# A change to a kernel

A Trainium2 kernel in raw Bass. Each change is traced through the code before it is run; then its result is given, and at the end why.

## The inputs

From the reference program:

~~~python
kernel_name = 'mk_flamingo_gated_d1_seqx_r2_b094e6'
~~~

The reference program's inputs, by name, type and shape:

~~~text
x: float32 [2, 1024, 2048]
ctx_4096: float32 [2, 2048, 2048]
g_xattn: float32 [1]
g_ffn: float32 [1]
L0_xattn_x1_scale: float32 [1]
L0_xattn_x1_zp: float32 [1]
L0_xattn_x2_scale: float32 [1]
L0_xattn_x2_zp: float32 [1]
L0_ffn_W_up: float32 [2048, 2048]
L0_ffn_gate_w: float32 [4, 2048]
L0_ffn_expert_bias: float32 [4]
L0_ffn_lora_A: float32 [4, 8, 2048]
L0_ffn_lora_B: float32 [4, 2048, 8]
~~~

## The kernel

This version passes the check below. Parts that the changes do not touch are left out, as marked.

~~~python
import concourse.bass as bass
from concourse import mybir
from contextlib import ExitStack
F32, BF16, F16, I32 = mybir.dt.float32, mybir.dt.bfloat16, mybir.dt.float16, mybir.dt.int32
ALU = mybir.AluOpType
ACT = mybir.ActivationFunctionType
AX = mybir.AxisListType
P = 128
MAGIC = float(2 ** 23)
EPS = 1e-5
def build(nc, x, ctx, w, b_t, scal, out):
    ROWS, D = x.shape
    TILES = ROWS // P
    KT = D // P
    PER = TILES // 2
    NB = 512
    NCH = D // NB
    E, R = 4, 8
    EXT = E + E * R
    WC = D + EXT
    CUT = [0, 416, 832, 1248, 1666, WC]
    GROUP = 8
    XB = 3
    FIRST_SUM = 7
    YS = 2.0 ** 9
    WS = 2.0 ** 14
    UN = 1.0 / (YS * WS)
    x_t = x.rearrange("(t p) d -> t p d", p=P)
    c_t = ctx.rearrange("(n p) d -> n p d", p=P)
    w_t = w.rearrange("(n p) d -> n p d", p=P)
    o_t = out.rearrange("(t p) d -> t p d", p=P)
    NCTX = c_t.shape[0]
    h_t = nc.dram_tensor("h_scratch", (TILES, P, D), F32).ap()
    bst_d = nc.dram_tensor("b_stack_scratch", (P, 2 * D), BF16).ap()
    es = ExitStack()
    with es:
        def sb(name, shape, dt):
            return es.enter_context(nc.sbuf_tensor(name, shape, dt))
        def sem(name):
            return es.enter_context(nc.semaphore(name))
        ARENA = 2 * KT * WC
        SHIFT = ARENA - NCTX * D
        arena = sb("arena", [P, ARENA], F16)
        X = sb("rows", [P, XB, D], F32)
        T = sb("normed", [P, D], F32)
        HL = sb("halves", [P, 2, D], F16)
        YT = sb("rows_T", [P, 2, KT, 2, P], F16)
        S0 = sb("stage0", [P, WC], F32)
        S1 = sb("stage1", [P, WC], F32)
        q1 = HL[:, 0, :].bitcast(BF16)
        q1T = YT[:, 1].rearrange("p k h m -> p (k h m)").bitcast(BF16).rearrange(
            "p (b k m) -> p b k m", b=2, k=KT)
        S2 = YT[:, 0].rearrange("p k h m -> p (k h m)").bitcast(F32)
        stages = [S0[:, 0:D], S1[:, 0:D], S2]
        Bst = S1[:, :].bitcast(BF16)[:, 0:2 * D].rearrange("p (j n) -> p j n", j=2)
        arena_bf = arena[:, :].bitcast(BF16)
        def Q(n):
            if isinstance(n, int):
                return arena_bf[:, SHIFT + n * D:SHIFT + (n + 1) * D]
            return arena_bf[:, bass.ds(n * D + SHIFT, D)]
        def W(kt, half, a=0, b=WC):
            if isinstance(kt, int):
                return arena[:, (2 * kt + half) * WC + a:(2 * kt + half) * WC + b]
            return arena[:, bass.ds((kt * 2 + half) * WC + a, b - a)]
        tb = arena[:, ARENA - 12 * D // 1 // 2 * 2:].rearrange("p (a n) -> p a n", n=D)
        braw = arena[:, ARENA - 2 * D:].bitcast(F32)
        bres = arena[:, ARENA - 4 * D:ARENA - 2 * D].bitcast(F32)
        bA = arena_bf[:, ARENA - 6 * D:ARENA - 5 * D]
        bB = arena_bf[:, ARENA - 5 * D:ARENA - 4 * D]
        NS = 10
        sc = sb("scal", [P, NS], F32)
        dv = sb("derived", [P, 24], F32)
        idb = sb("ident_bf", [P, P], BF16)
        idh = sb("ident_h", [P, P], F16)
        d1 = sb("delta1_parts", [P, 3, P], BF16)
        bn = sb("bn", [P, 4, 6], F32)
        ln = sb("ln", [P, 12], F32)
        rsum = sb("rsum", [P, 2], F32)
        wsum = sb("wsum", [P, KT], F32)
        wp = sb("wpow", [P, KT], F32)
        wa = sb("wscale", [P, KT], F32)
        wc = sb("wback", [P, KT], F32)
        rt = sb("route", [P, 3, E], F32)
        prio = sb("prio", [P, E], F32)
        rm = sb("route_max", [P, 2], F32)
        z = sb("z", [P, 3, E * R], F32)
        zb = sb("z_stack", [P, 2, 4, E * R], BF16)
        zT = sb("z_stack_T", [P, 2, P], BF16)
        names = ("rs1 rs2 c1 c2 m1 m2 dl1 dl2 tx tf coef cd ce pm PM rPM sc2 gs dh dm ct ctb").split()
        V = {n: dv[:, i:i + 1] for i, n in enumerate(names)}
        s1, z1, s2, z2, gx, gf = (sc[:, i:i + 1] for i in range(6))
        bias_row = sc[:, 6:6 + E]
        mean, var = ln[:, 0:1], ln[:, 1:2]
        ve, sd, u, au, bu, rstd, nmr = (ln[:, i:i + 1] for i in range(2, 9))
        bank = [es.enter_context(nc.psum_tensor(f"bank{i}", [P, NB], F32)) for i in range(8)]
        TR = [bank[5][:, :], bank[6][:, :]]
        ZP = bank[7][:, 0:P].bitcast(BF16)
        ztr = ZP.rearrange("p (j m) -> p j m", j=2)
        s_scal = sem("scal_loaded"); s_braw = sem("b_loaded"); s_bst = sem("b_stack_parked")
        s_bback = sem("b_stack_loaded")
        s_x = sem("row_tile_loaded"); s_st = sem("row_tile_stored")
        s_c = [sem(f"ctx_loaded{i}") for i in range(3)]
        s_w0 = sem("w_loaded0"); s_w1 = sem("w_loaded1")
        s_id = sem("constants_made"); s_dv = sem("derived_step"); s_tanh = sem("tanh_done")
        s_pool = sem("pool_step")
        s_bn = sem("bn_done"); s_ag = sem("aggr_done"); s_ve = sem("var_eps"); s_sd = sem("sd_done")
        s_nt = sem("newton_step"); s_norm = sem("normed"); s_relu = sem("relu_done"); s_clip = sem("clipped")
        s_q1 = sem("q1_ready"); s_xp = sem("x_corrected"); s_rs = sem("row_term")
        s_tr = sem("transposed"); s_ev = sem("transposes_out")
        s_mm = sem("chunk_done"); s_epi = sem("chunk_out")
        s_cr = sem("ctx_relu"); s_cc = sem("ctx_clipped"); s_q2 = sem("ctx_ready")
        s_sum = sem("w_abs_sum"); s_wp = sem("w_pow"); s_wa = sem("w_scale"); s_hi = sem("w_high")
        s_lo = sem("w_ready"); s_fr = sem("ctx_tile_free")
        s_pm = sem("pow_max"); s_PM = sem("pow_max_all"); s_sc = sem("scales_ready")
        s_yh = sem("y_high"); s_yl = sem("y_low"); s_yt = sem("yT_group"); s_ye = sem("yT_out")
        s_m2 = sem("chunk2_done"); s_dl = sem("delta_done"); s_rt = sem("route_step"); s_zs = sem("z_stack_ready")
        s_zt = sem("z_transposed"); s_ze = sem("zT_ready"); s_e2 = sem("chunk2_out")
        block = es.enter_context(nc.Block())
        def Xt(t):
            return X[:, t % XB, :]
        def Xc(t, a, b):
            if isinstance(t, int):
                return X[:, t % XB, a:b]
            return X[:, t % XB, a:b]
        @block.sync
        def _(sp):
            def row(t, src):
                if not isinstance(t, int) or t >= XB:
                    sp.wait_ge(s_st, 16 * (t - XB + 1))
                if not isinstance(t, int) or t >= 1:
                    sp.wait_ge(s_x, 16 * t)
                sp.dma_start(Xt(t), src).then_inc(s_x, 16)
            def ctx_tile(n, i):
                if not isinstance(n, int) or n >= 3:
                    sp.wait_ge(s_q2, n - 2)
                sp.dma_start(stages[i], c_t[n]).then_inc(s_c[i], 16)
            def load_w(buf, n):
                sp.dma_start(buf[:, :], w_t[n]).then_inc(s_w0 if buf is S0 else s_w1, 16)
            sp.dma_start(sc[:, :], scal).then_inc(s_scal, 16)
            row(0, x_t[0])
            for i in range(3):
# ... lines 142 to 155 left out
            ctx_tile(31, 1)
            sp.wait_ge(s_q2, 31)
            load_w(S0, FIRST_SUM)
            row(7, x_t[7])
            with sp.Fori(0, 2) as g:
                for i in range(4):
                    if i == 0:
                        sp.wait_ge(s_q2, NCTX)
                    sp.wait_ge(s_sum, 4 * g + max(i, 1))
                    load_w(S0 if i % 2 else S1, g * 4 + i + FIRST_SUM + 1)
                row(g + 8, x_t[g + 8])
            sp.wait_ge(s_sum, 8)
            load_w(S1, 0)
            row(10, x_t[10])
            with sp.Fori(1, 6) as j:
                sp.wait_ge(s_lo, j)
                load_w(S1, j)
                row(j + 10, x_t[j + 10])
            sp.wait_ge(s_lo, 6)
            load_w(S1, 6)
            row(TILES, h_t[0])
            for n in range(FIRST_SUM, KT):
                sp.wait_ge(s_sum, 9)
                if n > FIRST_SUM:
                    sp.wait_ge(s_lo, n - 1)
                load_w(S0 if n % 2 else S1, n)
                if n == FIRST_SUM:
                    row(TILES + 1, h_t[1])
            sp.wait_ge(s_lo, 15)
            sp.wait_ge(s_bst, 16)
            sp.dma_start(Bst.rearrange("p j n -> p (j n)"), bst_d).then_inc(s_bback, 16)
            with sp.Fori(2, TILES) as s:
                row(s + TILES, h_t[s])
        @block.gpsimd
        def _(pool):
            for qd in range(4):
                pool.dma_start(braw[32 * qd:32 * qd + 32, :], b_t).then_inc(s_braw, 16)
            for m in (idb, idh):
                nc.gpsimd.memset(m[:, :], 0.0).then_inc(s_pool, 1)
            for e in range(E):
                nc.gpsimd.memset(prio[:, e:e + 1], float(E - e)).then_inc(s_id, 1)
            nc.gpsimd.memset(d1[:, :, :], 0.0).then_inc(s_id, 1)
            pool.wait_ge(s_pool, 2)
            for m in (idb, idh):
                nc.gpsimd.affine_select(out=m[:, :], in_=m[:, :], compare_op=ALU.not_equal, fill=1.0, base=0,
                                        pattern=[[-1, P]], channel_multiplier=1).then_inc(s_id, 1)
            pool.wait_ge(s_braw, 64)
            nc.gpsimd.tensor_copy(bA, braw).then_inc(s_pool, 1)
            pool.wait_ge(s_pool, 3)
            nc.gpsimd.tensor_tensor(bres, braw, bA, ALU.subtract).then_inc(s_pool, 1)
            pool.wait_ge(s_pool, 4)
            nc.gpsimd.tensor_copy(bB, bres).then_inc(s_pool, 1)
            pool.wait_ge(s_pool, 5)
            nc.gpsimd.tensor_tensor(bres, bres, bB, ALU.subtract).then_inc(s_pool, 1)
            pool.wait_ge(s_pool, 6)
            nc.gpsimd.tensor_copy(bA[32:64, :], bB[32:64, :]).then_inc(s_pool, 1)
            nc.gpsimd.tensor_copy(bA[96:128, :], bB[96:128, :]).then_inc(s_pool, 1)
            nc.gpsimd.tensor_copy(bB[0:32, :], bres[0:32, :]).then_inc(s_pool, 1)
            nc.gpsimd.tensor_copy(bB[64:96, :], bres[64:96, :]).then_inc(s_pool, 1)
            pool.wait_ge(s_pool, 8)
            nc.gpsimd.tensor_copy(bB[32:64, :], braw[32:64, :]).then_inc(s_pool, 1)
            pool.wait_ge(s_pool, 11)
            pool.dma_start(bst_d[:, 0:D], bA).then_inc(s_bst, 8 * 2)
            pool.wait_ge(s_bst, 16)
            pool.dma_start(bst_d[:, D:2 * D], bB).then_inc(s_bst, 16)
            pool.wait_ge(s_pm, 1)
            nc.gpsimd.partition_all_reduce(V["PM"], V["pm"], P, bass.bass_isa.ReduceOp.max).then_inc(s_PM, 1)
            pool.wait_ge(s_bst, 32)
        @block.scalar
        def _(act):
            A = nc.scalar.activation
            def sqrt(t):
                act.wait_ge(s_ve, t + 1)
                A(sd, ve, ACT.Sqrt).then_inc(s_sd, 1)
            def relu(t):
                act.wait_ge(s_norm, t + 1)
                A(T[:, :], T[:, :], ACT.Relu, bias=z1, scale=V["rs1"]).then_inc(s_relu, 1)
            def quant(t):
                act.wait_ge(s_clip, t + 1)
                if not isinstance(t, int) or t >= 1:
                    act.wait_ge(s_tr, 2 * t)
                    act.wait_ge(s_xp, t)
# ... lines 238 to 245 left out
            def store(t, dst):
                act.wait_ge(s_epi, NCH * (t + 1))
                if not isinstance(t, int) or t >= 1:
                    act.wait_ge(s_st, 16 * t)
                act.dma_start(dst, Xt(t)).then_inc(s_st, 16)
            def store2(s):
                act.wait_ge(s_e2, 5 * (s + 1))
                act.wait_ge(s_st, 16 * (s + TILES))
                act.dma_start(o_t[s], Xt(s + TILES)).then_inc(s_st, 16)
            def evac(t, g, par):
                act.wait_ge(s_tr, 2 * t + g + 1)
                if not isinstance(t, int) or t >= 2:
                    act.wait_ge(s_mm, NCH * (t - 1))
                A(q1T[:, par, GROUP * g:GROUP * (g + 1), :].rearrange("p k m -> p (k m)"),
                  TR[g].bitcast(BF16), ACT.Copy).then_inc(s_ev, 1)
            def ctx_relu(n, i, count):
                act.wait_ge(s_c[i], 16 * (count + 1))
                A(stages[i], stages[i], ACT.Relu, bias=z2, scale=V["rs2"]).then_inc(s_cr, 1)
            def abs_sum(n, buf, count, dst):
                act.wait_ge(s_w0 if buf is S0 else s_w1, 16 * count)
                A(dst, buf[:, :], ACT.Abs, accum_out=wsum[:, n:n + 1] if isinstance(n, int)
                  else wsum[:, bass.ds(n, 1)]).then_inc(s_sum, 1)
            def w_high(n, buf):
                act.wait_ge(s_wa, n + 1)
                A(W(n, 0), buf[:, :], ACT.Identity, scale=wa[:, n:n + 1] if isinstance(n, int)
                  else wa[:, bass.ds(n, 1)]).then_inc(s_hi, 1)
            def y_high(s):
                act.wait_ge(s_norm, s + TILES + 1)
                if isinstance(s, int) and s == 0:
                    act.wait_ge(s_tr, 2 * TILES)
                else:
                    act.wait_ge(s_yt, 4 * s)
                    act.wait_ge(s_yl, s)
                A(HL[:, 0, :], Xt(s + TILES), ACT.Identity, bias=nmr, scale=rstd).then_inc(s_yh, 1)
            def z_out(s):
                act.wait_ge(s_zt, s + 1)
                if not isinstance(s, int) or s >= 1:
                    act.wait_ge(s_dl, 5 * s)
                A(zT[:, :, :].rearrange("p j m -> p (j m)"), ZP, ACT.Copy).then_inc(s_ze, 1)
            act.wait_ge(s_scal, 16)
            A(V["tx"], gx, ACT.Tanh).then_inc(s_tanh, 1)
            A(V["tf"], gf, ACT.Tanh).then_inc(s_tanh, 1)
            flag2 = act.alloc_register("delta2_bits")
            act.wait_ge(s_id, 8 + E)
            act.reg_load(flag2, V["dl2"][0:1, :].bitcast(I32))
            sqrt(0); relu(0)
            ctx_relu(0, 0, 0)
            quant(0)
            for i in (1, 2):
                ctx_relu(i, i, 0)
            for g in range(2):
                evac(0, g, 0)
            with act.Fori(1, 3) as g:
                for i in range(3):
                    ctx_relu(g * 3 + i, i, g)
# ... lines 301 to 309 left out
            def period(j, par, extra_early, extra_late):
                sqrt(j + 1); relu(j + 1)
                extra_early()
                quant(j + 1)
                store(j - 1, h_t[j - 1])
                extra_late()
                for g in range(2):
                    evac(j + 1, g, par)
# ... lines 318 to 328 left out
            def slot_sum(n):
                act.wait_ge(s_mm, NCH * PER)
                abs_sum(n, S1, n + 5, arena[:, n * 2 * WC:(n + 1) * 2 * WC].bitcast(F32) if isinstance(n, int)
                        else arena[:, bass.ds(n * (2 * WC), 2 * WC)].bitcast(F32))
# ... lines 333 to 337 left out
            def slot(n):
                buf = S0 if n % 2 else S1
                act.wait_ge(s_w0 if n % 2 else s_w1, 16 * ((n - 7) // 2 + 6) if n % 2 else 16 * ((n - 8) // 2 + 12))
                need = -(-((n + 1) * 2 * WC - SHIFT) // D) - KT
                if need >= KT:
                    act.wait_ge(s_mm, NCH * TILES)
                elif need > 0:
                    act.wait_ge(s_fr, need)
                w_high(n, buf)
# ... lines 347 to 367 left out
        def _(dve):
            v = nc.vector
            steps = [0]
            def step(ins):
                steps[0] += 1
                ins.then_inc(s_dv, 1)
                dve.wait_ge(s_dv, steps[0])
            dve.wait_ge(s_scal, 16)
            step(v.reciprocal(V["rs1"], s1))
            step(v.reciprocal(V["rs2"], s2))
            for zz, c, m, dl in ((z1, "c1", "m1", "dl1"), (z2, "c2", "m2", "dl2")):
                step(v.tensor_scalar(V[c], zz, 0.0, 255.0, ALU.max, ALU.min))
                step(v.tensor_scalar(V[c], V[c], MAGIC, -MAGIC, ALU.add, ALU.add))
                step(v.tensor_scalar(V[m], V[c], -1.0, -MAGIC, ALU.mult, ALU.add))
                step(v.tensor_tensor(V[dl], zz, V[c], ALU.subtract))
            dve.wait_ge(s_tanh, 2)
            step(v.tensor_tensor(V["coef"], s1, s2, ALU.mult))
            step(v.tensor_tensor(V["coef"], V["coef"], V["tx"], ALU.mult))
            step(v.tensor_scalar(V["cd"], V["coef"], V["dl2"], -1.0, ALU.mult, ALU.mult))
            step(v.tensor_scalar(V["ce"], V["cd"], V["dl1"], -float(D), ALU.mult, ALU.mult))
            dve.wait_ge(s_id, 3 + E)
            step(v.tensor_scalar(V["ct"], V["dl1"], -1.0, None, ALU.mult))
            for i in range(3):
                step(v.tensor_scalar(d1[:, i, :], d1[:, i, :], V["ct"], None, ALU.add))
                if i < 2:
                    step(v.tensor_tensor(V["ct"], V["ct"], d1[:, i, 0:1], ALU.subtract))
            v.tensor_scalar(V["dh"], V["ct"], 1.0, None, ALU.mult).then_inc(s_id, 5)
            def stats(t, scaled):
                dve.wait_ge(s_x, 16 * (t + 1))
                for i in range(4):
                    v.bn_stats(bn[:, i, :], Xc(t, i * 512, (i + 1) * 512)).then_inc(s_bn, 1)
                if scaled and not (isinstance(t, int) and t == TILES):
                    dve.wait_ge(s_yh, t - TILES)
                dve.wait_ge(s_bn, 4 * (t + 1))
                v.memset(ln[:, 9:10], 0.0)
                v.bn_aggr(ln[:, 0:2], bn[:, :, :].rearrange("p a b -> p (a b)")).then_inc(s_ag, 1)
                dve.wait_ge(s_ag, t + 1)
                v.tensor_scalar(ve, var, EPS, None, ALU.add).then_inc(s_ve, 1)
                dve.wait_ge(s_sd, t + 1)
                k = 5 if scaled else 4
                base = 5 * (t - TILES) + 4 * TILES if scaled else 4 * t
                v.reciprocal(u, sd).then_inc(s_nt, 1)
                dve.wait_ge(s_nt, base + 1)
                v.scalar_tensor_tensor(out=au, in0=u, scalar=u, in1=ve, op0=ALU.mult, op1=ALU.mult).then_inc(s_nt, 1)
                dve.wait_ge(s_nt, base + 2)
                f = YS if scaled else 1.0
                v.tensor_scalar(bu, au, -0.5 * f, 1.5 * f, ALU.mult, ALU.add).then_inc(s_nt, 1)
                dve.wait_ge(s_nt, base + 3)
                v.tensor_tensor(rstd, u, bu, ALU.mult).then_inc(s_nt, 1)
                dve.wait_ge(s_nt, base + 4)
                if scaled:
                    v.scalar_tensor_tensor(out=nmr, in0=mean, scalar=-1.0, in1=rstd, op0=ALU.mult,
                                           op1=ALU.mult).then_inc(s_nt, 1)
                    dve.wait_ge(s_nt, base + 5)
                    if isinstance(t, int) and t == TILES:
                        dve.wait_ge(s_q1, TILES)
                    else:
                        dve.wait_ge(s_yl, t - TILES)
                elif not isinstance(t, int) or t >= 1:
                    dve.wait_ge(s_q1, t)
                v.tensor_scalar(T[:, :], Xt(t), mean, rstd, ALU.subtract, ALU.mult).then_inc(s_norm, 1)
            def clip(t):
                dve.wait_ge(s_relu, t + 1)
                v.tensor_scalar(T[:, :], T[:, :], 255.0, MAGIC, ALU.min, ALU.add).then_inc(s_clip, 1)
            def epi(t):
                dve.wait_ge(s_xp, t + 1)
                for n in range(NCH):
                    dve.wait_ge(s_mm, NCH * t + n + 1)
                    xs = Xc(t, n * NB, (n + 1) * NB)
                    v.scalar_tensor_tensor(out=xs, in0=bank[n][:, :], scalar=V["coef"], in1=xs,
                                           op0=ALU.mult, op1=ALU.add).then_inc(s_epi, 1)
            def ctx_quant(n, i):
                dve.wait_ge(s_cr, n + 1)
                v.tensor_scalar(stages[i], stages[i], 255.0, MAGIC, ALU.min, ALU.add).then_inc(s_cc, 1)
                dve.wait_ge(s_cc, n + 1)
                v.tensor_scalar(Q(n), stages[i], V["m2"], None, ALU.add).then_inc(s_q2, 1)
            def powers(a, b, sums, count):
                dve.wait_ge(s_sum, sums)
# ... lines 446 to 449 left out
                dve.wait_ge(s_wp, count * 4 + 1)
                v.tensor_scalar(pc.bitcast(I32), pc.bitcast(I32), 0x7F800000, None, ALU.bitwise_and).then_inc(s_wp, 1)
                dve.wait_ge(s_wp, count * 4 + 2)
                v.reciprocal(ac, pc).then_inc(s_wp, 1)
                dve.wait_ge(s_wp, count * 4 + 3)
                v.tensor_scalar(ac, ac, WS, None, ALU.mult).then_inc(s_wp, 1)
                dve.wait_ge(s_wp, count * 4 + 4)
            def w_low(n, buf):
                dve.wait_ge(s_hi, n + 1)
                v.scalar_tensor_tensor(out=W(n, 1), in0=buf[:, :],
                                       scalar=wa[:, n:n + 1] if isinstance(n, int) else wa[:, bass.ds(n, 1)],
                                       in1=W(n, 0), op0=ALU.mult, op1=ALU.subtract).then_inc(s_lo, 1)
            def y_low(s):
                dve.wait_ge(s_yh, s + 1)
                if not isinstance(s, int) or s >= 1:
                    dve.wait_ge(s_yt, 4 * s)
                v.tensor_tensor(HL[:, 1, :], T[:, :], HL[:, 0, :], ALU.subtract).then_inc(s_yl, 1)
            def yT_out(s, g, par):
                dve.wait_ge(s_yt, 4 * s + g + 1)
                src = TR[g % 2].bitcast(F16).rearrange("p (a m) -> p a m", a=4)
                dst = YT[:, par, 4 * g:4 * g + 4].rearrange("p k h m -> p k (h m)")
                back = wc[:, 4 * g:4 * g + 4].unsqueeze(2).to_broadcast([P, 4, 2 * P])
                v.tensor_tensor(dst, src, back, ALU.mult).then_inc(s_ye, 1)
            def route(s):
                base = 16 * s
                G = bank[0][:, 0:E]
                Z = bank[0][:, E:EXT]
                k = [0]
                def link(ins):
                    k[0] += 1
                    ins.then_inc(s_rt, 1)
                    dve.wait_ge(s_rt, base + k[0])
                dve.wait_ge(s_m2, 5 * s + 1)
                link(v.scalar_tensor_tensor(out=rt[:, 0, :], in0=G, scalar=V["sc2"], in1=bias_row,
                                            op0=ALU.mult, op1=ALU.add))
                link(v.tensor_reduce(rm[:, 0:1], rt[:, 0, :], AX.X, ALU.max))
                link(v.scalar_tensor_tensor(out=rt[:, 1, :], in0=rt[:, 0, :], scalar=rm[:, 0:1], in1=prio[:, :],
                                            op0=ALU.is_ge, op1=ALU.mult))
                link(v.tensor_reduce(rm[:, 1:2], rt[:, 1, :], AX.X, ALU.max))
                link(v.tensor_scalar(rt[:, 2, :], rt[:, 1, :], rm[:, 1:2], None, ALU.is_equal))
                z0 = z[:, 0, :]
                link(v.tensor_tensor(z0.rearrange("p (e r) -> p e r", e=E), Z.rearrange("p (e r) -> p e r", e=E),
                                     rt[:, 2, :].unsqueeze(2).to_broadcast([P, E, R]), ALU.mult))
                if not isinstance(s, int) or s >= 1:
                    dve.wait_ge(s_zt, s)
                link(v.tensor_copy(zb[:, 0, 0, :], z0))
                link(v.tensor_tensor(z[:, 1, :], z0, zb[:, 0, 0, :], ALU.subtract))
                link(v.tensor_copy(zb[:, 0, 2, :], z[:, 1, :]))
                link(v.tensor_tensor(z[:, 2, :], z[:, 1, :], zb[:, 0, 2, :], ALU.subtract))
                link(v.tensor_copy(zb[:, 0, 1, :], zb[:, 0, 0, :]))
                link(v.tensor_copy(zb[:, 0, 3, :], zb[:, 0, 2, :]))
                link(v.tensor_copy(zb[:, 1, 0, :], zb[:, 0, 0, :]))
                link(v.tensor_copy(zb[:, 1, 1, :], z[:, 2, :]))
                link(v.tensor_copy(zb[:, 1, 2, :], zb[:, 0, 2, :]))
                link(v.tensor_copy(zb[:, 1, 3, :], z[:, 2, :]))
                assert k[0] == 16
                dve.sem_inc(s_zs, 1)
            def epi2(s, c):
                a, b = max(CUT[c], EXT), CUT[c + 1]
                dve.wait_ge(s_dl, 5 * s + c + 1)
                xs = Xc(s + TILES, a - EXT, b - EXT)
                v.scalar_tensor_tensor(out=xs, in0=bank[c][:, a - CUT[c]:b - CUT[c]], scalar=V["gs"], in1=xs,
                                       op0=ALU.mult, op1=ALU.add).then_inc(s_e2, 1)
            stats(0, False)
            clip(0)
            for i in range(3):
                ctx_quant(i, i)
            with dve.Fori(1, 3) as g:
                for i in range(3):
                    ctx_quant(g * 3 + i, i)
            stats(1, False)
            for i in range(3):
                if i == 1:
                    clip(1)
                ctx_quant(9 + i, i)
            dve.wait_ge(s_bst, 32)
            with dve.Fori(4, 6) as g:
                for i in range(3):
                    ctx_quant(g * 3 + i, i)
            def period(j, extra):
                stats(j + 1, False)
                epi(j - 1)
                clip(j + 1)
                extra()
            with dve.Fori(1, 5) as j:
                period(j, lambda: [ctx_quant(j * 3 + 15 + i, i) for i in range(3)])
            period(5, lambda: [ctx_quant(30 + i, i) for i in range(2)])
            with dve.Fori(6, 8) as j:
                period(j, lambda: None)
            def slot(n):
                powers(n, None if not isinstance(n, int) else n + 1, n + 10, n + 1)
                dve.sem_inc(s_wa, 1)
                w_low(n, S1)
# ... lines 543 to 556 left out
            for g in range(4):
                if g == 2:
                    w_low(7, S0)
                yT_out(0, g, 0)
            w_low(8, S1)
            w_low(9, S0)
            epi(15)
            for n in range(10, KT):
                w_low(n, S0 if n % 2 else S1)
            stats(17, True)
            y_low(1)
            route(0)
            dve.wait_ge(s_mm, NCH * TILES)
            for g in range(4):
                yT_out(1, g, 1)
            for c in range(5):
                epi2(0, c)
            def tile2(s, par):
                route(s)
                stats(s + TILES + 1, True)
                y_low(s + 1)
                for c in range(3):
                    epi2(s, c)
                for g in range(4):
                    if g == 2:
                        epi2(s, 3)
                    yT_out(s + 1, g, par)
                epi2(s, 4)
# ... lines 585 to 591 left out
        def _(pe):
            mmul = nc.tensor.matmul
            def transposes(t):
                pe.wait_ge(s_q1, t + 1)
                for g in range(2):
                    if not isinstance(t, int) or t >= 1:
                        pe.wait_ge(s_ev, 2 * t - 1 + g)
                    for i in range(GROUP):
                        k = GROUP * g + i
                        mm = nc.tensor.transpose(TR[g].bitcast(BF16)[:, i * P:(i + 1) * P],
                                                 q1[:, k * P:(k + 1) * P], idb[:, :])
                    mm.then_inc(s_tr, 1)
            def column_term(n, base):
                for i in range(3):
                    for kt in range(KT):
                        mm = mmul(bank[n][:, :], d1[:, i, :], Q(base + kt)[:, n * NB:(n + 1) * NB],
                                  start=False, stop=(i == 2 and kt == KT - 1), skip_group_check=True)
                return mm
            def free(t, n):
                if not isinstance(t, int) or t >= 1:
                    pe.wait_ge(s_epi, NCH * (t - 1) + n + 1)
            def by_chunks(t, par, base, slow, nxt):
                pe.wait_ge(s_ev, 2 * t + 2)
                for n in range(NCH):
                    free(t, n)
                    for kt in range(KT):
                        mm = mmul(bank[n][:, :], q1T[:, par, kt, :], Q(base + kt)[:, n * NB:(n + 1) * NB],
                                  start=(kt == 0), stop=(kt == KT - 1 and not slow), skip_group_check=slow)
                    if slow:
                        mm = column_term(n, base)
                    mm.then_inc(s_mm, 1)
                    if n == 2 and nxt:
                        transposes(t + 1)
            def by_depth(t, par, base, slow, at):
                pe.wait_ge(s_ev, 2 * t + 2)
                for n in range(NCH):
                    free(t, n)
                for kt in range(KT):
                    if t == 0:
                        pe.wait_ge(s_q2, kt + 1)
                    for n in range(NCH):
                        mm = mmul(bank[n][:, :], q1T[:, par, kt, :], Q(base + kt)[:, n * NB:(n + 1) * NB],
                                  start=(kt == 0), stop=(kt == KT - 1 and not slow), skip_group_check=slow)
                        if kt == KT - 1 and not slow:
                            mm.then_inc(s_mm, 1)
                    if t == TILES - 1 and not slow and kt < KT - 1:
                        freed(kt, mm)
                    at(kt)
                if slow:
                    for n in range(NCH):
                        column_term(n, base).then_inc(s_mm, 1)
                    if t == TILES - 1:
                        pe.sem_inc(s_fr, KT)
            def freed(kt, mm):
                mm.then_inc(s_fr, 1)
            def stage1(slow):
                by_depth(0, 0, 0, slow, lambda kt: transposes(1) if kt == 14 else None)
                by_chunks(1, 1, 0, slow, True)
# ... lines 650 to 659 left out
            def y_transposes(s, g):
                if g == 0:
                    pe.wait_ge(s_yl, s + 1)
                if isinstance(s, int) and s == 0 and g < 2:
                    pe.wait_ge(s_ev, 2 * TILES)
                else:
                    pe.wait_ge(s_ye, 4 * s + g - 1)
                for i in range(8):
                    k, h = 4 * g + i // 2, i % 2
                    mm = nc.tensor.transpose(TR[g % 2].bitcast(F16)[:, i * P:(i + 1) * P],
                                             HL[:, h, k * P:(k + 1) * P], idh[:, :])
                mm.then_inc(s_yt, 1)
            def products(c, kts, par, first, wait_w=False):
                a, b = CUT[c], CUT[c + 1]
                for kt in kts:
                    for yh, wh in ((0, 0), (0, 1), (1, 0)):
                        mm = mmul(bank[c][:, 0:b - a], YT[:, par, kt, yh, :], W(kt, wh, a, b),
                                  start=(first and kt == kts[0] and yh == 0 and wh == 0), stop=False,
                                  skip_group_check=True)
                return mm
            def lora(c):
                a, b = max(CUT[c], EXT), CUT[c + 1]
                for j in range(2):
                    mm = mmul(bank[c][:, a - CUT[c]:b - CUT[c]], zT[:, j, :], Bst[:, j, a - EXT:b - EXT],
                              start=False, stop=(j == 1), skip_group_check=True)
                mm.then_inc(s_dl, 1)
            def z_transposes(s):
                pe.wait_ge(s_zs, s + 1)
                if not isinstance(s, int) or s >= 1:
                    pe.wait_ge(s_ze, s)
                for j in range(2):
                    mm = nc.tensor.transpose(ztr[:, j, :], zb[:, j, :, :].rearrange("p a b -> p (a b)"), idb[:, :])
                mm.then_inc(s_zt, 1)
            def free2(s, c):
                pe.wait_ge(s_e2, 5 * (s - 1) + c + 1)
            def tile2(s, par, nxt):
                pe.wait_ge(s_ye, 4 * s + 4)
                for c in range(3):
                    free2(s, c)
                    products(c, range(KT), par, True).then_inc(s_m2, 1)
                    if c == 1:
                        z_transposes(s)
                pe.wait_ge(s_ze, s + 1)
                for c in range(3):
                    lora(c)
                if nxt:
                    y_transposes(s + 1, 0)
                    y_transposes(s + 1, 1)
                free2(s, 3)
                products(3, range(KT), par, True).then_inc(s_m2, 1)
                lora(3)
                if nxt:
                    y_transposes(s + 1, 2)
                    y_transposes(s + 1, 3)
                free2(s, 4)
                products(4, range(KT), par, True).then_inc(s_m2, 1)
                lora(4)
            flag1 = pe.alloc_register("delta1_bits")
            pe.wait_ge(s_id, 8 + E)
            pe.reg_load(flag1, V["dl1"][0:1, :].bitcast(I32))
            transposes(0)
            with pe.If_ne(flag1, 0):
                stage1(True)
            with pe.Else():
                stage1(False)
            LATE = 11
            pe.wait_ge(s_ye, 4)
# ... lines 727 to 732 left out
            for c in range(5):
                products(c, range(LATE, KT), 0, False).then_inc(s_m2, 1)
                if c == 1:
                    y_transposes(1, 0)
                    y_transposes(1, 1)
                if c == 3:
                    y_transposes(1, 2)
                    y_transposes(1, 3)
            z_transposes(0)
            pe.wait_ge(s_ze, 1)
            pe.wait_ge(s_bback, 16)
            for c in range(5):
                lora(c)
            with pe.Fori(0, TILES // 2 - 1) as i2:
                for o in range(2):
                    tile2(i2 * 2 + (1 + o), 1 - o, True)
            tile2(TILES - 1, 1, False)
def kernel(x, ctx_4096, g_xattn, g_ffn, L0_xattn_x1_scale, L0_xattn_x1_zp, L0_xattn_x2_scale, L0_xattn_x2_zp,
           L0_ffn_W_up, L0_ffn_gate_w, L0_ffn_expert_bias, L0_ffn_lora_A, L0_ffn_lora_B):
    import numpy as np
    import concourse.bacc as bacc
    from concourse.bass_utils import run_bass_kernel_spmd
    a = lambda v: np.asarray(v)
    B, S, D = x.shape
    E, R = L0_ffn_lora_A.shape[:2]
    arrays = {
        "x": a(x).reshape(B * S, D),
        "ctx": a(ctx_4096).reshape(-1, D),
        "w": np.ascontiguousarray(np.concatenate(
            [a(L0_ffn_gate_w), a(L0_ffn_lora_A).reshape(E * R, D), a(L0_ffn_W_up)], axis=0).T),
        "b_t": np.ascontiguousarray(a(L0_ffn_lora_B).transpose(0, 2, 1).reshape(E * R, D)),
        "scal": np.ascontiguousarray(np.tile(np.concatenate([a(v).reshape(-1) for v in (
            L0_xattn_x1_scale, L0_xattn_x1_zp, L0_xattn_x2_scale, L0_xattn_x2_zp, g_xattn, g_ffn,
            L0_ffn_expert_bias)])[None, :], (P, 1))),
    }
    nc = bacc.Bacc("TRN2", target_bir_lowering=False, num_devices=1)
    aps = {n: nc.dram_tensor(f"in_{n}", v.shape, mybir.dt.from_np(v.dtype), kind="ExternalInput").ap()
           for n, v in arrays.items()}
    out = nc.dram_tensor("out_0", (B * S, D), F32, kind="ExternalOutput").ap()
    build(nc, **aps, out=out)
    r = run_bass_kernel_spmd(nc, [{f"in_{n}": v for n, v in arrays.items()}], core_ids=[0])
    return r.results[0]["out_0"].reshape(B, S, D)
~~~

## The check

Each version is built for the chip and then run in the instruction-level simulator with its race detector on. The run must end, and the outputs must be finite and agree with the reference within bounds. A version can fail by a data race, a semaphore race, a deadlock, NaN or inf, wrong values, a read of memory that it has not written, or a refusal by the build. The simulator fills memory that was never written with NaN and refuses most reads of bytes that still belong to an earlier tile.

## Change 1, to the kernel above

~~~diff
--- before.py
+++ after.py
@@ -2,12 +2,15 @@
 from concourse import mybir
 from contextlib import ExitStack
 F32, BF16, F16, I32 = mybir.dt.float32, mybir.dt.bfloat16, mybir.dt.float16, mybir.dt.int32
+F32R = mybir.dt.float32r
 ALU = mybir.AluOpType
 ACT = mybir.ActivationFunctionType
 AX = mybir.AxisListType
 P = 128
 MAGIC = float(2 ** 23)
 EPS = 1e-5
+HIGH = -1024
+LINKS = 9
 def build(nc, x, ctx, w, b_t, scal, out):
     ROWS, D = x.shape
     TILES = ROWS // P
@@ -31,7 +34,6 @@
     o_t = out.rearrange("(t p) d -> t p d", p=P)
     NCTX = c_t.shape[0]
     h_t = nc.dram_tensor("h_scratch", (TILES, P, D), F32).ap()
-    bst_d = nc.dram_tensor("b_stack_scratch", (P, 2 * D), BF16).ap()
     es = ExitStack()
     with es:
         def sb(name, shape, dt):
@@ -46,13 +48,16 @@
         HL = sb("halves", [P, 2, D], F16)
         YT = sb("rows_T", [P, 2, KT, 2, P], F16)
         S0 = sb("stage0", [P, WC], F32)
-        S1 = sb("stage1", [P, WC], F32)
+        with nc.sbuf_tensor("stage1", [P, WC], F32) as S1:
+            pass
+        Bst = sb("b_stack", [3 * E * R, D], F32R)
         q1 = HL[:, 0, :].bitcast(BF16)
         q1T = YT[:, 1].rearrange("p k h m -> p (k h m)").bitcast(BF16).rearrange(
             "p (b k m) -> p b k m", b=2, k=KT)
         S2 = YT[:, 0].rearrange("p k h m -> p (k h m)").bitcast(F32)
         stages = [S0[:, 0:D], S1[:, 0:D], S2]
-        Bst = S1[:, :].bitcast(BF16)[:, 0:2 * D].rearrange("p (j n) -> p j n", j=2)
+        ZR = 3 * E * R
+        Braw = S1[0:ZR, 0:D]
         arena_bf = arena[:, :].bitcast(BF16)
         def Q(n):
             if isinstance(n, int):
@@ -62,16 +67,12 @@
             if isinstance(kt, int):
                 return arena[:, (2 * kt + half) * WC + a:(2 * kt + half) * WC + b]
             return arena[:, bass.ds((kt * 2 + half) * WC + a, b - a)]
-        tb = arena[:, ARENA - 12 * D // 1 // 2 * 2:].rearrange("p (a n) -> p a n", n=D)
-        braw = arena[:, ARENA - 2 * D:].bitcast(F32)
-        bres = arena[:, ARENA - 4 * D:ARENA - 2 * D].bitcast(F32)
-        bA = arena_bf[:, ARENA - 6 * D:ARENA - 5 * D]
-        bB = arena_bf[:, ARENA - 5 * D:ARENA - 4 * D]
         NS = 10
         sc = sb("scal", [P, NS], F32)
         dv = sb("derived", [P, 24], F32)
         idb = sb("ident_bf", [P, P], BF16)
         idh = sb("ident_h", [P, P], F16)
+        idf = sb("ident_f", [P, P], F32)
         d1 = sb("delta1_parts", [P, 3, P], BF16)
         bn = sb("bn", [P, 4, 6], F32)
         ln = sb("ln", [P, 12], F32)
@@ -83,9 +84,9 @@
         rt = sb("route", [P, 3, E], F32)
         prio = sb("prio", [P, E], F32)
         rm = sb("route_max", [P, 2], F32)
-        z = sb("z", [P, 3, E * R], F32)
-        zb = sb("z_stack", [P, 2, 4, E * R], BF16)
-        zT = sb("z_stack_T", [P, 2, P], BF16)
+        z0 = sb("z", [P, E * R], F32)
+        zb = sb("z_stack", [P, 3, E * R], F32)
+        zT = sb("z_stack_T", [ZR, P], F32)
         names = ("rs1 rs2 c1 c2 m1 m2 dl1 dl2 tx tf coef cd ce pm PM rPM sc2 gs dh dm ct ctb").split()
         V = {n: dv[:, i:i + 1] for i, n in enumerate(names)}
         s1, z1, s2, z2, gx, gf = (sc[:, i:i + 1] for i in range(6))
@@ -94,10 +95,9 @@
         ve, sd, u, au, bu, rstd, nmr = (ln[:, i:i + 1] for i in range(2, 9))
         bank = [es.enter_context(nc.psum_tensor(f"bank{i}", [P, NB], F32)) for i in range(8)]
         TR = [bank[5][:, :], bank[6][:, :]]
-        ZP = bank[7][:, 0:P].bitcast(BF16)
-        ztr = ZP.rearrange("p (j m) -> p j m", j=2)
-        s_scal = sem("scal_loaded"); s_braw = sem("b_loaded"); s_bst = sem("b_stack_parked")
-        s_bback = sem("b_stack_loaded")
+        ZP = bank[7][0:ZR, 0:P]
+        s_scal = sem("scal_loaded"); s_braw = sem("b_loaded"); s_bhi = sem("b_high")
+        s_bst = sem("b_stack_ready")
         s_x = sem("row_tile_loaded"); s_st = sem("row_tile_stored")
         s_c = [sem(f"ctx_loaded{i}") for i in range(3)]
         s_w0 = sem("w_loaded0"); s_w1 = sem("w_loaded1")
@@ -182,45 +182,22 @@
                 if n == FIRST_SUM:
                     row(TILES + 1, h_t[1])
             sp.wait_ge(s_lo, 15)
-            sp.wait_ge(s_bst, 16)
-            sp.dma_start(Bst.rearrange("p j n -> p (j n)"), bst_d).then_inc(s_bback, 16)
+            sp.dma_start(Braw, b_t).then_inc(s_braw, 16)
             with sp.Fori(2, TILES) as s:
                 row(s + TILES, h_t[s])
         @block.gpsimd
         def _(pool):
-            for qd in range(4):
-                pool.dma_start(braw[32 * qd:32 * qd + 32, :], b_t).then_inc(s_braw, 16)
-            for m in (idb, idh):
+            for m in (idb, idh, idf):
                 nc.gpsimd.memset(m[:, :], 0.0).then_inc(s_pool, 1)
             for e in range(E):
                 nc.gpsimd.memset(prio[:, e:e + 1], float(E - e)).then_inc(s_id, 1)
             nc.gpsimd.memset(d1[:, :, :], 0.0).then_inc(s_id, 1)
-            pool.wait_ge(s_pool, 2)
-            for m in (idb, idh):
+            pool.wait_ge(s_pool, 3)
+            for m in (idb, idh, idf):
                 nc.gpsimd.affine_select(out=m[:, :], in_=m[:, :], compare_op=ALU.not_equal, fill=1.0, base=0,
                                         pattern=[[-1, P]], channel_multiplier=1).then_inc(s_id, 1)
-            pool.wait_ge(s_braw, 64)
-            nc.gpsimd.tensor_copy(bA, braw).then_inc(s_pool, 1)
-            pool.wait_ge(s_pool, 3)
-            nc.gpsimd.tensor_tensor(bres, braw, bA, ALU.subtract).then_inc(s_pool, 1)
-            pool.wait_ge(s_pool, 4)
-            nc.gpsimd.tensor_copy(bB, bres).then_inc(s_pool, 1)
-            pool.wait_ge(s_pool, 5)
-            nc.gpsimd.tensor_tensor(bres, bres, bB, ALU.subtract).then_inc(s_pool, 1)
-            pool.wait_ge(s_pool, 6)
-            nc.gpsimd.tensor_copy(bA[32:64, :], bB[32:64, :]).then_inc(s_pool, 1)
-            nc.gpsimd.tensor_copy(bA[96:128, :], bB[96:128, :]).then_inc(s_pool, 1)
-            nc.gpsimd.tensor_copy(bB[0:32, :], bres[0:32, :]).then_inc(s_pool, 1)
-            nc.gpsimd.tensor_copy(bB[64:96, :], bres[64:96, :]).then_inc(s_pool, 1)
-            pool.wait_ge(s_pool, 8)
-            nc.gpsimd.tensor_copy(bB[32:64, :], braw[32:64, :]).then_inc(s_pool, 1)
-            pool.wait_ge(s_pool, 11)
-            pool.dma_start(bst_d[:, 0:D], bA).then_inc(s_bst, 8 * 2)
-            pool.wait_ge(s_bst, 16)
-            pool.dma_start(bst_d[:, D:2 * D], bB).then_inc(s_bst, 16)
             pool.wait_ge(s_pm, 1)
             nc.gpsimd.partition_all_reduce(V["PM"], V["pm"], P, bass.bass_isa.ReduceOp.max).then_inc(s_PM, 1)
-            pool.wait_ge(s_bst, 32)
         @block.scalar
         def _(act):
             A = nc.scalar.activation
@@ -281,12 +258,12 @@
                 act.wait_ge(s_zt, s + 1)
                 if not isinstance(s, int) or s >= 1:
                     act.wait_ge(s_dl, 5 * s)
-                A(zT[:, :, :].rearrange("p j m -> p (j m)"), ZP, ACT.Copy).then_inc(s_ze, 1)
+                A(zT[:, :].bitcast(F32R), ZP, ACT.Copy).then_inc(s_ze, 1)
             act.wait_ge(s_scal, 16)
             A(V["tx"], gx, ACT.Tanh).then_inc(s_tanh, 1)
             A(V["tf"], gf, ACT.Tanh).then_inc(s_tanh, 1)
             flag2 = act.alloc_register("delta2_bits")
-            act.wait_ge(s_id, 8 + E)
+            act.wait_ge(s_id, 9 + E)
             act.reg_load(flag2, V["dl2"][0:1, :].bitcast(I32))
             sqrt(0); relu(0)
             ctx_relu(0, 0, 0)
@@ -385,7 +362,7 @@
             step(v.tensor_tensor(V["coef"], V["coef"], V["tx"], ALU.mult))
             step(v.tensor_scalar(V["cd"], V["coef"], V["dl2"], -1.0, ALU.mult, ALU.mult))
             step(v.tensor_scalar(V["ce"], V["cd"], V["dl1"], -float(D), ALU.mult, ALU.mult))
-            dve.wait_ge(s_id, 3 + E)
+            dve.wait_ge(s_id, 4 + E)
             step(v.tensor_scalar(V["ct"], V["dl1"], -1.0, None, ALU.mult))
             for i in range(3):
                 step(v.tensor_scalar(d1[:, i, :], d1[:, i, :], V["ct"], None, ALU.add))
@@ -471,7 +448,7 @@
                 back = wc[:, 4 * g:4 * g + 4].unsqueeze(2).to_broadcast([P, 4, 2 * P])
                 v.tensor_tensor(dst, src, back, ALU.mult).then_inc(s_ye, 1)
             def route(s):
-                base = 16 * s
+                base = LINKS * s
                 G = bank[0][:, 0:E]
                 Z = bank[0][:, E:EXT]
                 k = [0]
@@ -487,23 +464,24 @@
                                             op0=ALU.is_ge, op1=ALU.mult))
                 link(v.tensor_reduce(rm[:, 1:2], rt[:, 1, :], AX.X, ALU.max))
                 link(v.tensor_scalar(rt[:, 2, :], rt[:, 1, :], rm[:, 1:2], None, ALU.is_equal))
-                z0 = z[:, 0, :]
-                link(v.tensor_tensor(z0.rearrange("p (e r) -> p e r", e=E), Z.rearrange("p (e r) -> p e r", e=E),
+                link(v.tensor_tensor(z0[:, :].rearrange("p (e r) -> p e r", e=E), Z.rearrange("p (e r) -> p e r", e=E),
                                      rt[:, 2, :].unsqueeze(2).to_broadcast([P, E, R]), ALU.mult))
                 if not isinstance(s, int) or s >= 1:
                     dve.wait_ge(s_zt, s)
-                link(v.tensor_copy(zb[:, 0, 0, :], z0))
-                link(v.tensor_tensor(z[:, 1, :], z0, zb[:, 0, 0, :], ALU.subtract))
-                link(v.tensor_copy(zb[:, 0, 2, :], z[:, 1, :]))
-                link(v.tensor_tensor(z[:, 2, :], z[:, 1, :], zb[:, 0, 2, :], ALU.subtract))
-                link(v.tensor_copy(zb[:, 0, 1, :], zb[:, 0, 0, :]))
-                link(v.tensor_copy(zb[:, 0, 3, :], zb[:, 0, 2, :]))
-                link(v.tensor_copy(zb[:, 1, 0, :], zb[:, 0, 0, :]))
-                link(v.tensor_copy(zb[:, 1, 1, :], z[:, 2, :]))
-                link(v.tensor_copy(zb[:, 1, 2, :], zb[:, 0, 2, :]))
-                link(v.tensor_copy(zb[:, 1, 3, :], z[:, 2, :]))
-                assert k[0] == 16
+                for i in (0, 2):
+                    link(v.tensor_scalar(zb[:, i, :].bitcast(I32), z0[:, :].bitcast(I32), HIGH, None,
+                                         ALU.bitwise_and))
+                link(v.tensor_tensor(zb[:, 1, :], z0[:, :], zb[:, 0, :], ALU.subtract))
+                assert k[0] == LINKS
                 dve.sem_inc(s_zs, 1)
+            def b_stack():
+                dve.wait_ge(s_braw, 16)
+                v.tensor_scalar(T[0:ZR, :].bitcast(I32), Braw.bitcast(I32), HIGH, None,
+                                ALU.bitwise_and).then_inc(s_bhi, 1)
+                dve.wait_ge(s_bhi, 1)
+                v.tensor_copy(Bst[0:64, :], T[0:64, :]).then_inc(s_bst, 1)
+                v.tensor_tensor(Bst[64:ZR, :], Braw[64:ZR, :], T[64:ZR, :],
+                                ALU.subtract).then_inc(s_bst, 1)
             def epi2(s, c):
                 a, b = max(CUT[c], EXT), CUT[c + 1]
                 dve.wait_ge(s_dl, 5 * s + c + 1)
@@ -522,7 +500,6 @@
                 if i == 1:
                     clip(1)
                 ctx_quant(9 + i, i)
-            dve.wait_ge(s_bst, 32)
             with dve.Fori(4, 6) as g:
                 for i in range(3):
                     ctx_quant(g * 3 + i, i)
@@ -565,6 +542,7 @@
                 w_low(n, S0 if n % 2 else S1)
             stats(17, True)
             y_low(1)
+            b_stack()
             route(0)
             dve.wait_ge(s_mm, NCH * TILES)
             for g in range(4):
@@ -679,17 +657,13 @@
                 return mm
             def lora(c):
                 a, b = max(CUT[c], EXT), CUT[c + 1]
-                for j in range(2):
-                    mm = mmul(bank[c][:, a - CUT[c]:b - CUT[c]], zT[:, j, :], Bst[:, j, a - EXT:b - EXT],
-                              start=False, stop=(j == 1), skip_group_check=True)
-                mm.then_inc(s_dl, 1)
+                mmul(bank[c][:, a - CUT[c]:b - CUT[c]], zT[:, :].bitcast(F32R), Bst[:, a - EXT:b - EXT],
+                     start=False, stop=True, skip_group_check=True).then_inc(s_dl, 1)
             def z_transposes(s):
                 pe.wait_ge(s_zs, s + 1)
                 if not isinstance(s, int) or s >= 1:
                     pe.wait_ge(s_ze, s)
-                for j in range(2):
-                    mm = nc.tensor.transpose(ztr[:, j, :], zb[:, j, :, :].rearrange("p a b -> p (a b)"), idb[:, :])
-                mm.then_inc(s_zt, 1)
+                nc.tensor.transpose(ZP, zb[:, :, :].rearrange("p a b -> p (a b)"), idf[:, :]).then_inc(s_zt, 1)
             def free2(s, c):
                 pe.wait_ge(s_e2, 5 * (s - 1) + c + 1)
             def tile2(s, par, nxt):
@@ -715,7 +689,7 @@
                 products(4, range(KT), par, True).then_inc(s_m2, 1)
                 lora(4)
             flag1 = pe.alloc_register("delta1_bits")
-            pe.wait_ge(s_id, 8 + E)
+            pe.wait_ge(s_id, 9 + E)
             pe.reg_load(flag1, V["dl1"][0:1, :].bitcast(I32))
             transposes(0)
             with pe.If_ne(flag1, 0):
@@ -740,7 +714,7 @@
                     y_transposes(1, 3)
             z_transposes(0)
             pe.wait_ge(s_ze, 1)
-            pe.wait_ge(s_bback, 16)
+            pe.wait_ge(s_bst, 2)
             for c in range(5):
                 lora(c)
             with pe.Fori(0, TILES // 2 - 1) as i2:
@@ -760,7 +734,7 @@
         "ctx": a(ctx_4096).reshape(-1, D),
         "w": np.ascontiguousarray(np.concatenate(
             [a(L0_ffn_gate_w), a(L0_ffn_lora_A).reshape(E * R, D), a(L0_ffn_W_up)], axis=0).T),
-        "b_t": np.ascontiguousarray(a(L0_ffn_lora_B).transpose(0, 2, 1).reshape(E * R, D)),
+        "b_t": np.ascontiguousarray(np.tile(a(L0_ffn_lora_B).transpose(0, 2, 1).reshape(E * R, D), (3, 1))),
         "scal": np.ascontiguousarray(np.tile(np.concatenate([a(v).reshape(-1) for v in (
             L0_xattn_x1_scale, L0_xattn_x1_zp, L0_xattn_x2_scale, L0_xattn_x2_zp, g_xattn, g_ffn,
             L0_ffn_expert_bias)])[None, :], (P, 1))),
~~~

### Trace

1. Hunks in order.
- Constants: `F32R`, `HIGH = -1024`, `LINKS = 9`.
- DRAM: `bst_d` goes.
- SBUF: `S1` is opened in its own `with ... : pass`. Then `Bst = sb("b_stack", [96, D], F32R)` is allocated, and `Braw = S1[0:96, 0:D]`. The arena views `tb`, `braw`, `bres`, `bA`, `bB` go. `idf` is added. `z0` replaces `z`, `zb` and `zT` become fp32, and `ZP` is `bank[7][0:96, 0:128]`.
- Semaphores: `s_bback` goes, `s_bhi` comes, `s_bst` is renamed.
- sync: `Braw` is loaded after `s_lo` 15.
- gpsimd: the B split goes; a third identity comes.
- scalar: `z_out` writes `zT` as F32R; the `s_id` wait is 9+E.
- vector: `s_id` 4+E, `route` has 9 links, new `b_stack()`, `s_bst` 32 wait gone.
- tensor: one matmul per `lora`, one fp32 transpose, waits changed. Host: `b_t` is tiled three times.

2. Counts on `s_id`. Pool gives E for `prio`, 1 for `d1`, 3 for identities: 4+E, which is DVE's wait. DVE's `.then_inc(s_id, 5)` makes 9+E, the ACT and PE waits. The three memsets give `s_pool` 3, matching `pool.wait_ge(s_pool, 3)`. These close.

3. Route links. Scores, max, priority, max, is_equal, masked z: 6. The loop `for i in (0, 2)` adds 2 and the subtraction 1: 9, equal to `LINKS`. At s=0 waits reach 9; at s=7 base is 63; at s=15 base is 135 and the last wait is 144. The subtraction reads `zb[:, 0, :]`, which its link has awaited. Rewriting `zb` at s≥1 is behind `s_zt` ≥ s. This closes.

4. Arithmetic of the stack. `zb` blocks are high, low, high. `Bst` rows 0..63 are the high part of B twice, and rows 64..95 are `Braw - T`, the low part. The product is zh·Bh + zl·Bh + zh·Bl: of the four block products only low·low is missing. Mask -1024 clears ten mantissa bits, leaving 13. The values are plausible.

5. Operands. The transpose reads fp32 `zb` as [128, 96] with an fp32 identity and writes 96 partitions by 128 fp32, 512 bytes of bank 7. Both `lora` operands have 96 partitions starting at 0. The widest outputs, chunks 3 and 4, are 1666-1248 = 2084-1666 = 418 columns, under 512. Partition slices start at 0 and 64. `zT` is written through F32R by ACT, `Bst` by DVE into an F32R tensor. No illegal operand appears.

6. Order around `Braw`. The load waits for `s_lo` 15, meaning `w_low(0)` to `w_low(14)` are done. `S1` holds even n, so its last reader is `w_low(14)`; tile 15 is in `S0`. `b_stack` waits for `s_braw` 16. The mask write to `T` is awaited through `s_bhi`, then the copy overwrites rows 0..63 of the raw bytes, which only the finished mask read. Rows 64..95 are subtracted in place. PE waits for `s_bst` 2. Aliasing of `Bst` onto `Braw` itself closes.

7. `T` before `b_stack`. `y_low(1)` reads `T`, and `b_stack` writes `T[0:ZR, :]` with no wait on `s_yl` 2, whereas `stats` does wait for `s_yl` before writing `T`. Both instructions are on VectorE, whose queue is strict FIFO, with a drain between instructions; the Trainium skill warns only that a same-engine read after write is unsafe, while this is a write after a read. Whether the detector objects remains open, and the finding does not rest on it.

8. Where does `Bst` lie? `nc.sbuf_tensor("stage1", ...)` is a context manager, and the block is `pass`, so its space is released at once. `Bst` is the next allocation and takes the start of those bytes. Space in bytes per partition:
- arena 2·16·2084·2 = 133376; X 24576; T 8192; HL 8192; YT 16384; S0 8336: 199056.
- Bst 8192, ending at 207248.
- later tensors: sc 40, dv 96, idb 256, idh 256, idf 512, d1 768, bn 96, ln 48, rsum 8, four of 64 = 256, rt 48, prio 16, rm 8, z 128, zb 384, zT 512: 3432.
The total is 210680, under about 208 KiB. Were the release not to reuse the space, adding 8336 would give 219016, over the limit. So the reuse is needed for the kernel to fit.

9. Does `Bst` cover all of `S1`? `S1` is [P, WC] fp32 with WC = 2048+36 = 2084: 8336 bytes, 199056 to 207392. `Bst` covers 8192 bytes, to 207248. The last 144 bytes of `S1`, columns 2048..2083, are given to whatever is allocated next, first `sc` (40 bytes) and then `dv` (96 bytes). Ordinary small padding shifts which of them is hit but not the overlap.

10. Who touches the tail? `load_w` does `sp.dma_start(buf[:, :], w_t[n])`, a full 2084-column write. In the `Fori(0, 2)` loop, i=0 writes `S1` with weight tile 8 after `s_q2` ≥ NCTX and `s_sum` ≥ 1. Later it writes tile 10, then 12 and 14, then `load_w(S1, 0)` and onward. That places W_up values over `s1`, `z1`, `gx`, the bias row and the entries of `dv`.

11. Are the readers of those bytes ordered against that DMA? `relu(t)` reads `bias=z1, scale=V["rs1"]` for each later row tile, and `epi` reads `V["coef"]` for each chunk. The DMA's printed waits are on `s_q2` and `s_sum`. Neither counts `s_relu` or `s_epi`, and the readers wait for `s_norm`, `s_xp`, `s_mm`, not directly for `s_w1`. So a DMA write on SP's queue and reads on ACT and DVE of the same bytes have nothing between them. DVE's `epi` continues to tile 15, well beyond these loads. The left-out lines of the row periods do not alter the printed `epi` and `relu` waits.

12. Even in a fortunate order the values are lost: `coef` and `z1` become weights after the first full `S1` load, so outputs would be wrong too. The race is met while the loads are in flight, before any output comparison.

13. Weighing. The counts, the split of z and B, and the in-place `Bst` build hold. The size mismatch, 8192 against 8336 bytes, makes every full `S1` load hit the scalars and derived constants, with unordered readers on two engines. A race report is expected first, and a refusal for space is the lesser alternative if the allocator did not reuse the bytes.

Verdict before the run: it fails with a data race (chance of passing: 7 in 100).

### Result

The version failed with a data race.

~~~text
RaceCondition: Single-core race (core 0)
READ(derived) without proper synchronization with prior op WRITE(stage1) that updates w_loaded1 to 16, but this READ only waited on w_loaded1 >= 0. The prior op is SDMA packets on HWDGE queue of SP (qSPDynamicHW) engines 0,1,2,3,4,5,6,7,8,9,10,11,12,13,14,15 (#42 on engine 0).
Prior Instruction I-215 :  SP DMACopy out=[dt.float32@stage1_set:[[2084, 128], [1, 2084]], R64[SP_bcreg0_lo:SP_bcreg0_hi]] in=[dt.float32@in_w_set:R[SP_tmp_213][[2084, 128], [1, 2084]], R64[SP_bcreg0_lo:SP_bcreg0_hi]] queue=qSPDynamicHW mode=Copy oob_is_err=True cce_op=AluOpType.bypass single_packet=False ant_dge_precooked=True  update:S[w_loaded1]+=16
Current Instruction I-1595 : DVE TensorScalarPtr out=[dt.float32@rows_set:R[DVE_tmp_1593][[6144, 128], [1, 512]]] in=[dt.float32@bank0_set:[[512, 128], [1, 512]], dt.float32@derived_set+10:[[24, 128], [1, 1]], dt.float32@rows_set:R[DVE_tmp_1593][[6144, 128], [1, 512]]] op0=AluOpType.mult reverse0=False op1=AluOpType.add reverse1=False apply_transpose=False is_tensor_scalar_addr=False is_scalar_tensor_tensor=True is_tensor_tensor_scan=False negate_second_output=False  update:S[chunk_out]++1
~~~

## Trying a fix

Steps 9 to 11 found it: I-215 is a full `load_w` into `stage1`; I-1595 is `epi` reading `derived_set+10`, which is `V["coef"]`. `b_stack` must reserve all 8336 bytes, not 8192; widening its allocation mends every tenant of the tail at once.

~~~diff
--- before.py
+++ after.py
@@ -51,5 +51,5 @@
         with nc.sbuf_tensor("stage1", [P, WC], F32) as S1:
             pass
-        Bst = sb("b_stack", [3 * E * R, D], F32R)
+        Bst = sb("b_stack", [3 * E * R, WC], F32R)[:, 0:D]
         q1 = HL[:, 0, :].bitcast(BF16)
         q1T = YT[:, 1].rearrange("p k h m -> p (k h m)").bitcast(BF16).rearrange(
~~~

The allocation named `b_stack` now spans all 2084 columns of `stage1`, so `sc`, `dv` and `idb` start past every `load_w`. The view keeps D columns for `b_stack()` and `lora`. Space grows by 144 bytes, to 210824 of about 208 KiB. No count moves. The remaining risks are a fault the race hid: the unwaited reuse of `T` around `b_stack()`, the fp32r operands, or accuracy. `T` is reused on one in-order engine, so these weigh less. Chance of passing: 80 in 100.

The patched version failed with a data race.

~~~text
RaceCondition: Single-core race (core 0)
WRITE(normed) without proper synchronization with prior op READ(normed) which is DVE instruction #442, but this WRITE is only synchronized with DVE instructions through #441.
Prior Instruction I-1960 : DVE TensorTensor wait:S[yT_group]>=4 out=[dt.float16@halves_set+2048:[[4096, 128], [1, 2048]]] in=[dt.float32@normed_set:[[2048, 128], [1, 2048]], dt.float16@halves_set:[[4096, 128], [1, 2048]]] op=AluOpType.subtract  update:S[y_low]++1
Current Instruction I-1962 : DVE TensorScalarPtr wait:S[b_loaded]>=16 out=[dt.int32@normed_set:[[2048, 96], [1, 2048]]] in=[dt.int32@stage1_set:[[2084, 96], [1, 2048]], -1024] op0=AluOpType.bitwise_and reverse0=False op1=AluOpType.bypass reverse1=False apply_transpose=False is_tensor_scalar_addr=False is_scalar_tensor_tensor=False is_tensor_tensor_scan=False negate_second_output=False  update:S[b_high]++1
~~~

### A second try, on top of the first

The first fault is gone: the report on `derived` no longer appears, and a race that it hid now shows, the one step 7 left open. I-1960 is the subtraction in `y_low(1)`, which reads `T` (`normed`) and raises `y_low`. I-1962 is the mask in `b_stack()`, which writes `T` after `s_braw` 16 only. DVE has waited for its own work through #441, while the read is #442; `s_braw` comes from SP's load and says nothing of it. Queue order alone is not accepted for this write after a read on VectorE. `stats` shows the rule with `dve.wait_ge(s_yl, t - TILES)`. A repair by `s_yl` must wait for its second count: calls 0 and 1 give one each. Beside the existing wait is the narrowest place. The next write of `T`, in `stats(18, True)`, follows the awaited links of `route(0)`, issued after the readers in `b_stack()`.

~~~diff
--- before.py
+++ after.py
@@ -476,4 +476,5 @@
                 dve.sem_inc(s_zs, 1)
             def b_stack():
+                dve.wait_ge(s_yl, 2)
                 dve.wait_ge(s_braw, 16)
                 v.tensor_scalar(T[0:ZR, :].bitcast(I32), Braw.bitcast(I32), HIGH, None,
~~~

`stats(18, True)` needs the same `s_yl` 2 before anything else raises it, so the count exists, and both increments come from DVE work already issued; no deadlock is added and no byte moves. Inside `b_stack()` the mask is awaited through `s_bhi`, and the later two instructions touch different rows. What remains is the later use of `T`, if waits on newer DVE work do not cover its readers, and the still unseen fp32r product and bounds. Chance of passing: 82 in 100.

The patched version passed the check.

The run confirms both edits together, since the wait was not tested without the wider allocation; the patched version was not run on a chip. It also shows that the later write of `T` needs no wait of its own: awaited DVE work issued after `b_stack()`, such as the links of `route(0)` and `route(1)`, stands before it. The patch cures the fault and keeps the whole change, at the price of 144 bytes. The wider allocation removes the harm that a chip would meet. The added wait answers the detector's report on one in-order engine, and nothing printed shows that a chip would fail without it. Calling `b_stack()` after `route(0)` is another place (not run). `y_low(0)` stands in left-out lines.

## Why change 1 failed

A released buffer that is still written needs its whole footprint, measured at the widest write through the old handle, kept clear of tensors whose values are live during those writes. This comes from the code's sizes and the first message. Before the change, `sb("stage1", ...)` held those bytes to the end. A chip would be harmed too, since the addresses overlap and `coef` would be a weight at every read after the load, such as those of `epi(15)` (not run).

The second rule comes from the second message: the detector also wants a counted wait or an explicit drain between a read and a later write on VectorE. The old kernel had no write of `T` between `y_low(1)` and the next `stats`, which waits for `s_yl`.

The trace in hindsight. The forecast was right, by the right cause. Steps 9 to 11 decided it. One step is false: step 6, "`S1` holds even n", since `load_w(S1, j)` also puts tiles 1, 3 and 5 there; even n holds only from 7 on, and `w_low(14)` is still the last reader. Recounted, the total of 210680 bytes stands. The first result settles that the released space was reused and that `derived` lies under the tail. The first try's run settles the doubt in step 7: the detector does object to the write of `T` after `y_low(1)`, and the first race had hidden this. The trace did not ask about the same order one step later, where the `stats` of row tile 18 overwrites `T` after `b_stack` has read it; the patched version passes with no wait on `s_bst` there. The overwritten values in step 12 were not run; with the whole footprint reserved, the patched version does not have that fault. Step 11 is too broad in saying that nothing lies between the loads and the readers. SP also waits for `s_st` in `row`, and `row(7)` puts `epi(0)` to `epi(4)` before the loads of the loop; the race is with later readers. How far the `relu` reads of step 11 are unordered rests partly on left-out lines.

To carry over. When a buffer is released early and its bytes are given to a successor while its old handle is still written, compare both footprints in bytes per partition, using the widest access through the old handle, and see which tensors fall under any remainder. When a new step borrows a scratch buffer, look also for a counted wait that covers its last reader, even one on the same engine; a wait on that reader or on later work of its engine can serve.
